# A change to a kernel

A Trainium2 kernel in raw Bass for eight cores. Each change is traced through the code before it is run; then its result is given, and at the end why.

## The inputs

From the reference program:

~~~python
kernel_name = 'mk_seq_preln_d2_jaxref_1024_8b3606'
~~~

The reference program's inputs, by name, type and shape, before any split over the cores:

~~~text
L0_attn_x: float32 [8, 2048, 1024]
L0_attn_Wq: float32 [1024, 1024]
L0_attn_bq: float32 [1024]
L0_attn_Wk: float32 [1024, 1024]
L0_attn_bk: float32 [1024]
L0_attn_Wv: float32 [1024, 1024]
L0_attn_bv: float32 [1024]
L0_attn_Wo: float32 [1024, 1024]
L0_attn_bo: float32 [1024]
L0_attn_decay_params: float32 [16, 2]
L0_attn_mix_weights: float32 [16, 2]
L0_ffn_weight: float32 [1024, 1024]
L0_ffn_bias: float32 [1024]
L1_attn_Wq: float32 [1024, 1024]
L1_attn_bq: float32 [1024]
L1_attn_Wk: float32 [1024, 1024]
L1_attn_bk: float32 [1024]
L1_attn_Wv: float32 [1024, 1024]
L1_attn_bv: float32 [1024]
L1_attn_Wo: float32 [1024, 1024]
L1_attn_bo: float32 [1024]
L1_attn_ln_gamma: float32 [1024]
L1_attn_ln_beta: float32 [1024]
L1_ffn_w_gate: float32 [2816, 1024]
L1_ffn_w_up: float32 [2816, 1024]
L1_ffn_w_down: float32 [1024, 2816]
~~~

## The kernel

This version passes the check below. Parts that the changes do not touch are left out, as marked.

~~~python
import numpy as np
import ml_dtypes
from contextlib import ExitStack
import concourse.bass as bass
import concourse.mybir as mybir
from concourse.bass_utils import run_bass_kernel_spmd
F32 = mybir.dt.float32
BF16 = mybir.dt.bfloat16
F16 = mybir.dt.float16
AF = mybir.ActivationFunctionType
ALU = mybir.AluOpType
AX = mybir.AxisListType
BFNP = ml_dtypes.bfloat16
T = 2048
D = 1024
NT = T // 128
NC = D // 128
NH = 16
NHP = 8
LNEPS = 1e-5
NI = 22
I_DIM = 2816
SB_LOW, SB_END = 16512, 229344
WD_AT = SB_END - (NI * D + 2 * NC * I_DIM) * 2
class Space:
    def __init__(self, nc, prefix, at):
        self.nc, self.prefix, self.at = nc, prefix, at
    def __call__(self, name, shape, dtype):
        size = int(np.prod(shape[1:])) * mybir.dt.size(dtype)
        t = self.nc.alloc_sbuf_tensor_at(self.prefix + name, shape, dtype, offset=self.at)
        self.at += (size + 31) // 32 * 32
        assert self.at <= SB_END, (self.prefix + name, self.at)
        return t
class Tally:
    def __init__(self, nc, name):
        self.sem = nc.alloc_semaphore(name)
        self.n = 0
    def up(self):
        self.n += 1
        return 1
class Common:
    def __init__(self, nc):
# ... lines 43 to 57 left out
        self.qk_in = [[nc.alloc_semaphore(f"qk_weights_in{n}{i}") for i in range(2)] for n in range(2)]
        self.wo_in = [nc.alloc_semaphore(f"wo_in{i}") for i in range(2)]
        self.w_loaded = nc.alloc_semaphore("ffn_weights_in")
def layer_norm_stats(v, x, lst, c, bn, nbn, mean_var):
    for i in range(2):
        v.bn_stats(lst[:, c + 6 * i:c + 6 * i + 6], x[:, i * 512:(i + 1) * 512]).then_inc(bn, 1)
    v.wait_ge(bn, nbn)
    v.bn_aggr(lst[:, c + 12:c + 14], lst[:, c:c + 12]).then_inc(mean_var, 1)
FP8 = mybir.dt.float8e4
U16 = mybir.dt.uint16
ROUND = float(2 ** 22)
def block_scales(v, dv, xg, bm, nblk, qmax, eps):
    v.wait_ge(dv.sem, dv.n)
    v.tensor_reduce(bm[:, 0:nblk].unsqueeze(2), xg, AX.X, ALU.max,
                    apply_absolute_value=True).then_inc(dv.sem, dv.up())
    yield
    v.wait_ge(dv.sem, dv.n)
    v.tensor_scalar(bm[:, nblk:2 * nblk], bm[:, 0:nblk], 1.0 / qmax, eps,
                    ALU.mult, ALU.max).then_inc(dv.sem, dv.up())
    yield
    v.wait_ge(dv.sem, dv.n)
    v.reciprocal(bm[:, 2 * nblk:3 * nblk], bm[:, nblk:2 * nblk]).then_inc(dv.sem, dv.up())
    yield
def quant_fp6(v, dv, x_ap, out_ap, scr, nblk, done, blk=32):
    W = nblk * blk
# ... lines 83 to 99 left out
class Prep:
    def __init__(self, nc, nm, at, jobs, slab, quant, blk):
        sb = Space(nc, nm, at)
        self.units = [(w, s, c, s0, ww) for w, s, nch, width, ww in jobs
                      for c in range(nch) for s0 in range(0, width, ww)]
        self.quant, self.blk, self.i = quant, blk, 0
        self.scr = {k: sb(k, [128, slab], dt)
                    for k, dt in (("q8", FP8),)}
        self.scr["bm"] = sb("bm", [128, 3 * slab // blk], F32)
        self.wch = [sb(f"wch{i}", [128, slab], F32) for i in range(2)]
        self.wqb = [sb(f"wqb{i}", [128, slab], BF16) for i in range(2)]
        self.loaded = [nc.alloc_semaphore(f"{nm}loaded{i}") for i in range(2)]
        self.quantised = nc.alloc_semaphore(nm + "quantised")
        self.stored = [nc.alloc_semaphore(f"{nm}stored{i}") for i in range(2)]
    def load(self, sp, i):
        w, s, c, s0, ww = self.units[i]
        if i >= 2:
            sp.wait_ge(self.quantised, i - 1)
        sp.dma_start(out=self.wch[i % 2][:, 0:ww],
                     in_=w.ap()[c * 128:(c + 1) * 128, s0:s0 + ww]).then_inc(self.loaded[i % 2], 16)
    def sync_units(self, sp, a, b):
        if a == 0:
            self.load(sp, 0)
        for i in range(a, min(b, len(self.units))):
            if i + 1 < len(self.units):
                self.load(sp, i + 1)
            w, s, c, s0, ww = self.units[i]
            sp.wait_ge(self.quantised, i + 1)
            sp.dma_start(out=s.ap()[c * 128:(c + 1) * 128, s0:s0 + ww],
                         in_=self.wqb[i % 2][:, 0:ww]).then_inc(self.stored[i % 2], 16)
    def vector_units(self, v, dv, a, b):
        for i in range(a, min(b, len(self.units))):
            ww = self.units[i][4]
            v.wait_ge(self.loaded[i % 2], 16 * (i // 2 + 1))
            if i >= 1:
                v.wait_ge(self.quantised, i)
            if i >= 2:
                v.wait_ge(self.stored[i % 2], 16 * (i // 2))
            yield from self.quant(v, dv, self.wch[i % 2][:, 0:ww], self.wqb[i % 2][:, 0:ww], self.scr,
                                  ww // self.blk, self.quantised)
    def sync_end(self, sp):
        n = len(self.units)
        sp.wait_ge(self.stored[0], 16 * ((n + 1) // 2))
        sp.wait_ge(self.stored[1], 16 * (n // 2))
class Prep4:
    def __init__(self, nc, nm, at, jobs):
        sb = Space(nc, nm, at)
        self.units = [(w, s, c, s0, ww) for w, s, nch, width, ww in jobs
                      for c in range(nch) for s0 in range(0, width, ww)]
        self.y = [sb(f"y{i}", [128, 1024], F32) for i in range(2)]
        self.q = [sb(f"q{i}", [128, 1024], BF16) for i in range(2)]
        self.mag = [sb(f"mag{i}", [128, 1024], BF16) for i in range(2)]
        self.bm = [sb(f"bm{i}", [128, 192], F32) for i in range(2)]
        self.wch = [sb(f"wch{i}", [128, 1024], F32) for i in range(4)]
        self.wqb = [sb(f"wqb{i}", [128, 1024], BF16) for i in range(4)]
        self.loaded = [nc.alloc_semaphore(f"{nm}loaded{i}") for i in range(4)]
        self.stored = [nc.alloc_semaphore(f"{nm}stored{i}") for i in range(4)]
        self.step = [nc.alloc_semaphore(f"{nm}lane_steps{i}") for i in range(2)]
        self.quantised = nc.alloc_semaphore(nm + "quantised")
    def load(self, sp, i):
        w, s, c, s0, ww = self.units[i]
        if i >= 4:
            sp.wait_ge(self.quantised, i - 3)
        sp.dma_start(out=self.wch[i % 4][:, 0:ww],
                     in_=w.ap()[c * 128:(c + 1) * 128, s0:s0 + ww]).then_inc(self.loaded[i % 4], 16)
    def sync_units(self, sp):
        n = len(self.units)
        for i in range(3):
            self.load(sp, i)
        for i in range(n):
            if i + 3 < n:
                self.load(sp, i + 3)
            w, s, c, s0, ww = self.units[i]
            sp.wait_ge(self.quantised, i + 1)
            sp.dma_start(out=s.ap()[c * 128:(c + 1) * 128, s0:s0 + ww],
                         in_=self.wqb[i % 4][:, 0:ww]).then_inc(self.stored[i % 4], 16)
    def sync_end(self, sp):
        for b in range(4):
            sp.wait_ge(self.stored[b], 16 * len(range(b, len(self.units), 4)))
    def lane(self, v, lane):
        for u in range(lane, len(self.units), 2):
            ww = self.units[u][4]
            nb, k, sem = ww // 16, 7 * (u // 2), self.step[lane]
            y, q, mag, bm, x = self.y[lane], self.q[lane], self.mag[lane], self.bm[lane], self.wch[u % 4]
            xg = x[:, 0:ww].rearrange("p (n i) -> p n i", i=16)
            yg = y[:, 0:ww].rearrange("p (n i) -> p n i", i=16)
            v.wait_ge(self.loaded[u % 4], 16 * (u // 4 + 1))
            if u >= 2:
                v.wait_ge(self.quantised, u - 1)
            v.tensor_reduce(bm[:, 0:nb].unsqueeze(2), xg, AX.X, ALU.max, apply_absolute_value=True).then_inc(sem, 1)
            yield
            v.wait_ge(sem, k + 1)
            v.tensor_scalar(bm[:, 64:64 + nb], bm[:, 0:nb], 1.0 / 6.0, 1e-12, ALU.mult, ALU.max).then_inc(sem, 1)
            yield
            v.wait_ge(sem, k + 2)
            v.reciprocal(bm[:, 128:128 + nb], bm[:, 64:64 + nb]).then_inc(sem, 1)
            yield
            v.wait_ge(sem, k + 3)
            v.tensor_tensor(yg, xg, bm[:, 128:128 + nb].unsqueeze(2).broadcast_to([128, nb, 16]), ALU.mult).then_inc(sem, 1)
            yield
            v.wait_ge(sem, k + 4)
            v.tensor_scalar(mag.bitcast(U16)[:, 0:ww], y.bitcast(U16)[:, 1:2 * ww:2], 0x7F80, 0x0B40,
                            ALU.bitwise_and, ALU.bitwise_or).then_inc(sem, 1)
            yield
            v.wait_ge(sem, k + 5)
            v.scalar_tensor_tensor(out=y[:, 0:ww], in0=mag[:, 0:ww], scalar=1.5 * ROUND, in1=y[:, 0:ww],
                                   op0=ALU.max, op1=ALU.add).then_inc(sem, 1)
            yield
            v.wait_ge(sem, k + 6)
            v.scalar_tensor_tensor(out=q[:, 0:ww], in0=mag[:, 0:ww], scalar=1.5 * ROUND, in1=y[:, 0:ww],
                                   op0=ALU.max, op1=ALU.subtract).then_inc(sem, 1)
            yield
            v.wait_ge(sem, k + 7)
            if u >= 4:
                v.wait_ge(self.stored[u % 4], 16 * (u // 4))
            v.tensor_tensor(self.wqb[u % 4][:, 0:ww].rearrange("p (n i) -> p n i", i=16),
                            q[:, 0:ww].rearrange("p (n i) -> p n i", i=16),
                            bm[:, 64:64 + nb].unsqueeze(2).broadcast_to([128, nb, 16]), ALU.mult).then_inc(self.quantised, 1)
            yield
    def vector_units(self, v):
        lanes = [self.lane(v, 0), self.lane(v, 1)]
        for _ in range(8 * len(self.units) // 2):
            for steps in lanes:
                next(steps, None)
                yield
def advance(steps, n):
    for _ in range(n):
        next(steps, None)
def build_fused():
    nc = bass.Bass("TRN2", target_bir_lowering=False)
    x0 = nc.dram_tensor("x", [T, D], F32, kind="ExternalInput")
    y = nc.dram_tensor("y", [T, D], F32, kind="ExternalOutput")
    x2 = nc.dram_tensor("xs2", [T, D], F32, kind="Internal")
    x3 = nc.dram_tensor("xs3", [T, D], F32, kind="Internal")
    def attn_dram(layer, pre):
        d = {}
        for nm, shape in (("wqT", [D, D]), ("wkT", [D, D]), ("wvT", [D, D]),
                          ("woT", [D, D]), ("bq_pc", [128, NC]), ("bk_pc", [128, NC]),
                          ("bv_row", [1, D]), ("bo_row", [1, D])):
            d[nm] = nc.dram_tensor(pre + nm, shape, F32, kind="ExternalInput")
        if layer == 0:
            d["dpmix"] = nc.dram_tensor(pre + "dpmix", [NH, 4], F32, kind="ExternalInput")
            d["gtab"] = nc.dram_tensor(pre + "gtab", [NH, NG], F16, kind="Internal")
        else:
            d["gb"] = nc.dram_tensor(pre + "gb", [1, 2 * D], F32, kind="ExternalInput")
        return d
    dv = Tally(nc, "vector_steps")
    dA = attn_dram(0, "a0_")
    f0_w = nc.dram_tensor("f0_w", [D, D], F32, kind="ExternalInput")
    f0_b = nc.dram_tensor("f0_b_row", [1, D], F32, kind="ExternalInput")
    f0_stg = nc.dram_tensor("f0_stg", [D, D], BF16, kind="Internal")
    dC = attn_dram(1, "a1_")
    f1_wg = nc.dram_tensor("f1_wg", [I_DIM, D], F32, kind="ExternalInput")
    f1_wu = nc.dram_tensor("f1_wu", [I_DIM, D], F32, kind="ExternalInput")
    f1_wd = nc.dram_tensor("f1_wd", [D, I_DIM], F32, kind="ExternalInput")
    stg_g = nc.dram_tensor("f1_stg_g", [I_DIM, D], BF16, kind="Internal")
    stg_u = nc.dram_tensor("f1_stg_u", [I_DIM, D], BF16, kind="Internal")
    stg_d = nc.dram_tensor("f1_stg_dn", [D, I_DIM], BF16, kind="Internal")
    cm = Common(nc)
    prep = Prep(nc, "p0_", cm.wo_at, [(f0_w, f0_stg, NC, D, D)], D, quant_fp6, 32)
    heads(nc, dv, "a0_", 0, cm, dA, x0, prep)
    rows0(nc, cm, dA, dC, x0, x2, f0_stg, f0_b)
    prep = Prep4(nc, "p1_", SB_END - 42 * 1024, [(f1_wg, stg_g, NI, D, D), (f1_wu, stg_u, NI, D, D),
                                                 (f1_wd, stg_d, NC, I_DIM, 704)])
    heads(nc, dv, "a1_", 1, cm, dC, x2, prep)
    weights = rows1(nc, cm, dC, x2, x3, (stg_g, stg_u, stg_d))
    ffn1(nc, cm, x3, y, stg_d, weights)
    return nc
NSTEP = NHP * 64
NG = 2 * T - 1
PROJECT_AT = [(), (), (0,), (1,), (2, 3), (4,), (5,), (6, 7)]
GROUPS = [(1, 0), (0, 0), (1, 1), (1, 2), (1, 3), (0, 1), (0, 2), (0, 3)]
def heads(nc, dv, pre, layer, cm, dram, x_d, prep):
    ctx = ExitStack()
    sb = Space(nc, pre, cm.rest)
    def ps(name, shape, dtype=F32):
        return ctx.enter_context(nc.psum_tensor(pre + name, shape, dtype))
    def sem(name):
        return nc.alloc_semaphore(pre + name)
    LAG = 3 if layer == 0 else 2
    NE, NM = LAG + 2, 3
    attn, u_fm, v_all, wqk, eye, ones, epsb = cm.attn, cm.u_fm, cm.v_all, cm.wqk, cm.eye, cm.ones, cm.epsb
    bq, bk = sb("bq", [128, NC], F32), sb("bk", [128, NC], F32)
    qkb = [[sb(f"{n}b{i}", [128, T], BF16) for i in range(2)] for n in "qk"]
    ebf = [sb(f"ebf{i}", [128, 1024], BF16) for i in range(NE)]
    lsum, rec = sb("lsum", [128, 512], F32), sb("rec", [128, 512], F32)
    if layer == 0:
        lst = sb("lst", [128, 2 * 16], F32)
        msk = [sb(f"msk{i}", [128, 1024], F32) for i in range(NM)]
        emask = [sb(f"emask{i}", [128, 2 * 4096], F16) for i in range(2)]
        dm = sb("dm", [16, 8], F32)
        dist, gtmp = emask[1].bitcast(F32)[0:16, 0:NG], [msk[n][0:16, :] for n in range(2)]
        gtab = emask[0][0:16, 0:NG]
        a32 = attn.bitcast(F32)
        xt = [a32[:, i * D:(i + 1) * D] for i in range(2)] + [qkb[j][1].bitcast(F32)[:, 0:D] for j in range(2)]
        bvb = a32[:, 2 * D:3 * D]
        ubf = [attn[:, 6 * D + i * D:7 * D + i * D] for i in range(2)]
        wv = attn[:, 8 * D:16 * D]
        assert sb.at <= cm.wo_at
    psS = [ps("psS0", [128, 1024]), ps("psS1", [128, 1024])]
    pA, pB, pj = [ps("pA0", [128, 512]), ps("pA1", [128, 512])], ps("pB", [128, 512]), ps("pj", [128, 512])
    ptr = [pA[0].bitcast(BF16), pB.bitcast(BF16)]
    def pqk(i):
        return pA[1] if i == 1 else pj
    def projecting(g):
        if g < 24:
            return 2 + g // 4, range(2 * (g % 4), 2 * (g % 4) + 2)
        if g < NSTEP - 40:
            return 8 + (g - 24) // 8, PROJECT_AT[g % 8]
        return None, ()
    c_in = sem("consts_in")
    w_in = cm.qk_in[layer]
    qk, qe = sem("qk_projected"), sem("qk_copied")
    sc, ex, pvd = sem("scores"), sem("exps"), sem("pv_done")
    lnd, rc, at = sem("sums_log"), sem("recip"), sem("attn_written")
    if layer == 0:
        bv_in, wv_in, c_one, eye_in = sem("bv_in"), sem("wv_in"), sem("ones_set"), sem("eye_in")
        x_in = [sem(f"x_in{i}") for i in range(4)]
        bn, mv_s, ln_s, rstd_s, u_s = sem("bn"), sem("mean_var"), sem("ln_var"), sem("rstd"), sem("u_written")
        tr, cp = sem("transposed"), sem("u_fm_copied")
        vp, ve = sem("v_projected"), sem("v_copied")
        mk = sem("masked")
        dm_in, dist_in = sem("decays_in"), sem("dist_in")
        mix_v, mix_a = sem("mix_vector"), sem("mix_scalar")
        g_a, g_v, tab_out = sem("decay_exp"), sem("decay_summed"), sem("decays_out")
        em_in = [sem(f"emask_in{i}") for i in range(2)]
    def gpsimd_heads(g):
        if layer == 0:
            g.dma_start(out=wv.rearrange("p (c f) -> p c f", c=NC),
                        in_=dram["wvT"].ap().rearrange("(c p) f -> p c f", p=128)).then_inc(wv_in, 16)
        for hp in range(NHP):
            if hp == 2 and layer == 0:
                prep.sync_units(g, 0, len(prep.units))
                prep.sync_end(g)
                g.dma_start(out=cm.wo[0][:].rearrange("p (c f) -> p c f", c=NC),
                            in_=dram["woT"].ap().rearrange("(c p) f -> p c f", p=128)).then_inc(cm.wo_in[0], 16)
            if hp < 2 and layer == 1:
                continue
            if hp >= 2:
                g.wait_ge(qk, 8 * (hp - 1))
            for j, src in enumerate((dram["wqT"], dram["wkT"])):
                g.dma_start(out=wqk[hp % 2][:, j * D:(j + 1) * D].rearrange("p (c f) -> p c f", c=NC),
                            in_=src.ap().rearrange("(c p) f -> p c f", p=128)
                            [:, :, hp * 128:(hp + 1) * 128]).then_inc(w_in[hp % 2], 16)
        if layer == 1:
            g.wait_ge(qk, 8 * NHP)
            g.dma_start(out=cm.wo[1].rearrange("p (c f) -> p c f", c=NC),
                        in_=dram["woT"].ap().rearrange("(c p) f -> p c f", p=128)).then_inc(cm.wo_in[1], 16)
    def load_emask(sp, hp):
        if hp >= 2:
            sp.wait_ge(mk, 64 * (hp - 1))
        for h2 in range(2):
            h = 2 * hp + h2
            sp.dma_start(out=emask[hp % 2][:, h2 * 4096:h2 * 4096 + 3968],
                         in_=bass.AP(dram["gtab"], h * NG, [[1, 128], [1, 3968]])).then_inc(em_in[hp % 2], 16)
    def sync_heads(sp):
        def load_x(t):
            if t >= 4:
                sp.wait_ge(u_s, t - 3)
            sp.dma_start(out=xt[t % 4], in_=x_d.ap()[t * 128:(t + 1) * 128, :]).then_inc(x_in[t % 4], 16)
        if layer == 0:
            load_x(0)
            sp.dma_start(out=eye[:], in_=cm.eye_d.ap()).then_inc(eye_in, 16)
            for t in range(1, 4):
                load_x(t)
            sp.dma_start(out=dm[:, 0:4], in_=dram["dpmix"].ap()).then_inc(dm_in, 16)
            sp.dma_start(out=bvb, in_=dram["bv_row"].ap().broadcast_to([128, D])).then_inc(bv_in, 16)
            sp.dma_start(out=dist, in_=cm.dist.ap().broadcast_to([16, NG])).then_inc(dist_in, 16)
        sp.dma_start(out=bq[:], in_=dram["bq_pc"].ap()).then_inc(c_in, 16)
        sp.dma_start(out=bk[:], in_=dram["bk_pc"].ap()).then_inc(c_in, 16)
        if layer == 0:
            for t in range(4, NT):
                load_x(t)
            sp.wait_ge(g_v, 4)
            sp.dma_start(out=dram["gtab"].ap(), in_=gtab).then_inc(tab_out, 16)
            sp.wait_ge(tab_out, 16)
            for hp in range(NHP):
                load_emask(sp, hp)
        else:
            prep.sync_units(sp)
            prep.sync_end(sp)
    def vector_heads(v):
        def decays():
            v.wait_ge(dm_in, 16)
            v.tensor_scalar(dm[:, 0:2], dm[:, 0:2], 0.01, 0.9999, ALU.max, ALU.min).then_inc(mix_v, 1)
            v.tensor_reduce(dm[:, 4:5], dm[:, 2:4], AX.X, ALU.max).then_inc(mix_v, 1)
            v.wait_ge(mix_v, 2)
            v.tensor_scalar(dm[:, 2:4], dm[:, 2:4], dm[:, 4:5], None, ALU.subtract).then_inc(mix_v, 1)
        def mix():
            v.wait_ge(mix_a, 2)
            v.tensor_reduce(dm[:, 5:6], dm[:, 2:4], AX.X, ALU.add).then_inc(mix_v, 1)
            v.wait_ge(mix_v, 4)
            v.reciprocal(dm[:, 6:7], dm[:, 5:6]).then_inc(mix_v, 1)
            v.wait_ge(mix_v, 5)
            v.tensor_scalar(dm[:, 2:4], dm[:, 2:4], dm[:, 6:7], 0.125, ALU.mult, ALU.mult).then_inc(mix_v, 1)
        def table(k):
            cw = min(1024, NG - 1024 * k)
            v.wait_ge(g_a, 2 * k + 2)
            v.tensor_tensor(gtab[:, 1024 * k:1024 * k + cw], gtmp[0][:, 0:cw], gtmp[1][:, 0:cw], ALU.add).then_inc(g_v, 1)
        def stats(t):
            v.wait_ge(x_in[t % 4], 16 * (t // 4 + 1))
            if t >= 2:
                v.wait_ge(u_s, t - 1)
            layer_norm_stats(v, xt[t % 4], lst, (t % 2) * 16, bn, 2 * t + 2, mv_s)
        def normalise(t):
            c0 = (t % 2) * 16
            v.wait_ge(rstd_s, t + 1)
            if t >= 2:
                v.wait_ge(tr, t - 1)
            v.tensor_scalar(ubf[t % 2], xt[t % 4], lst[:, c0 + 12:c0 + 13], lst[:, c0 + 14:c0 + 15],
                            ALU.subtract, ALU.mult).then_inc(u_s, 1)
        def v_copy(t):
            if t == 0:
                v.wait_ge(bv_in, 16)
            v.wait_ge(vp, t + 1)
            v.tensor_tensor(v_all[:, t * D:(t + 1) * D], psS[t % 2][:], bvb, ALU.add).then_inc(ve, 1)
        if layer == 0:
            v.memset(epsb[:], LNEPS).then_inc(c_one, 1)
            v.memset(ones[:], 1.0).then_inc(c_one, 1)
            units = prep.vector_units(v, dv, 0, len(prep.units))
            stats(0)
            for t in range(NT):
                if t + 1 < NT:
                    stats(t + 1)
                normalise(t)
                if t >= 2:
                    v_copy(t - 2)
                if t == 4:
                    decays()
                if t == 5:
                    mix()
                if 7 <= t < 11:
                    table(t - 7)
                if t >= 3:
                    advance(units, 6)
            v_copy(NT - 2)
            v_copy(NT - 1)
            for _ in units:
                pass
        def weigh(b):
            v.wait_ge(rc, b + 1)
            v.tensor_mul(attn[:, (b // 4) * T + (b % 4) * 512:(b // 4) * T + (b % 4 + 1) * 512],
                         pA[b % 2][:], rec[:]).then_inc(at, 1)
        def qk_copy(i):
            hp, (j, ts) = i // 8, GROUPS[i % 8]
            v.wait_ge(qk, i + 1)
            if hp >= 2:
                v.wait_ge(sc, 64 * (hp - 1))
            v.tensor_scalar(qkb[j][hp % 2][:, ts * 512:(ts + 1) * 512], pqk(i)[:],
                            (bq, bk)[j][:, hp:hp + 1], None, ALU.add).then_inc(qe, 1)
        if layer == 0:
            for g in range(NSTEP):
                hp, qb, kc = g // 64, g // 16 % 4, g % 16
                if g % 64 == 0:
                    v.wait_ge(em_in[hp % 2], 32 * (hp // 2 + 1))
                c0 = (T - 1) + qb * 512 - kc * 128
                m3 = msk[g % NM][:].rearrange("p (h w) -> p h w", h=2)
                p3 = psS[g % 2][:].rearrange("p (h w) -> p h w", h=2)
                em = emask[hp % 2][:]
                e3 = bass.AP(em.tensor, em.offset + 4094 - c0, [em.ap[0], [4096, 2], [-1, 512]])
                v.wait_ge(sc, g + 1)
                if g >= NM:
                    v.wait_ge(ex, g - NM + 1)
                v.tensor_tensor(m3, p3, e3, ALU.mult).then_inc(mk, 1)
                if kc == 2 and g >= 16:
                    weigh(g // 16 - 1)
        else:
            v.wait_ge(c_in, 32)
            qk_copy(0)
            qk_copy(1)
            units = prep.vector_units(v)
            for h in range(64):
                advance(units, 2)
                if h % 2 == 0 and h >= 2:
                    weigh(h // 2 - 1)
                if h < 3:
                    advance(units, 3)
                    qk_copy(2 + 2 * h)
                    advance(units, 5)
                    qk_copy(3 + 2 * h)
                else:
                    advance(units, 8)
                    if h < 59:
                        qk_copy(5 + h)
            for _ in units:
                pass
        weigh(31)
    def scalar_heads(s):
        def rstd(t):
            c0 = (t % 2) * 16
            s.wait_ge(mv_s, t + 1)
            s.activation(out=lst[:, c0 + 15:c0 + 16], in_=lst[:, c0 + 13:c0 + 14], func=AF.Ln, bias=epsb[:, 0:1]).then_inc(ln_s, 1)
            s.wait_ge(ln_s, t + 1)
            s.activation(out=lst[:, c0 + 14:c0 + 15], in_=lst[:, c0 + 15:c0 + 16], func=AF.Exp,
                         scale=np.float32(-0.5)).then_inc(rstd_s, 1)
        def u_copy(t):
            s.wait_ge(tr, t + 1)
            s.activation(out=u_fm[:].rearrange("p (c w) -> p c w", c=NC)[:, :, t * 128:(t + 1) * 128],
                         in_=ptr[t % 2][:].rearrange("p (c w) -> p c w", c=NC), func=AF.Identity,
                         bias=np.float32(0.0)).then_inc(cp, 1)
        def qk_copy(i):
            hp, (j, ts) = i // 8, GROUPS[i % 8]
            s.wait_ge(qk, i + 1)
            if hp >= 2:
                s.wait_ge(sc, 64 * (hp - 1))
            s.activation(out=qkb[j][hp % 2][:, ts * 512:(ts + 1) * 512], in_=pqk(i)[:], func=AF.Identity,
                         bias=(bq, bk)[j][:, hp:hp + 1]).then_inc(qe, 1)
        def table(k):
            cw = min(1024, NG - 1024 * k)
            if k == 0:
                s.wait_ge(dist_in, 16)
            else:
                s.wait_ge(g_v, k)
            for n in range(2):
                s.activation(out=gtmp[n][:, 0:cw], in_=dist[:, 1024 * k:1024 * k + cw], func=AF.Exp, scale=dm[:, n:n + 1],
                             bias=dm[:, 2 + n:3 + n]).then_inc(g_a, 1)
        if layer == 0:
            s.wait_ge(c_one, 1)
            rstd(0)
            for t in range(NT):
                if t + 1 < NT:
                    rstd(t + 1)
                u_copy(t)
                if t == 4:
                    s.wait_ge(mix_v, 3)
                    s.activation(out=dm[:, 0:2], in_=dm[:, 0:2], func=AF.Ln).then_inc(mix_a, 1)
                    s.activation(out=dm[:, 2:4], in_=dm[:, 2:4], func=AF.Exp).then_inc(mix_a, 1)
                if t == 6:
                    s.wait_ge(mix_v, 6)
                    s.activation(out=dm[:, 2:4], in_=dm[:, 2:4], func=AF.Ln).then_inc(mix_a, 1)
                    s.wait_ge(mix_a, 3)
                if 7 <= t < 11:
                    table(t - 7)
        s.wait_ge(c_in, 32)
        if layer == 0:
            for i in range(2):
                qk_copy(i)
        def recip(b):
            s.wait_ge(pvd, 16 * (b + 1))
            s.activation(out=lsum[:], in_=pB[:], func=AF.Ln).then_inc(lnd, 1)
            s.wait_ge(lnd, b + 1)
            if b:
                s.wait_ge(at, b)
            s.activation(out=rec[:], in_=lsum[:], func=AF.Exp, scale=np.float32(-1.0)).then_inc(rc, 1)
        for g in range(NSTEP):
            if g >= NE:
                s.wait_ge(pvd, g - NE + 1)
            if layer == 0:
                s.wait_ge(mk, g + 1)
                s.activation(out=ebf[g % NE][:], in_=msk[g % NM][:], func=AF.Exp).then_inc(ex, 1)
                i, cs = projecting(g)
                if NC - 1 in cs:
                    qk_copy(i)
            else:
                s.wait_ge(sc, g + 1)
                s.activation(out=ebf[g % NE][:], in_=psS[g % 2][:], func=AF.Exp,
                             scale=np.float32(0.125)).then_inc(ex, 1)
            if g % 16 == 0 and g >= 16:
                recip(g // 16 - 1)
        recip(31)
    def tensor_heads(pe):
        def transposes(t):
            if t == 0:
                pe.wait_ge(eye_in, 16)
            pe.wait_ge(u_s, t + 1)
            if t >= 2:
                pe.wait_ge(cp, t - 1)
            for c in range(NC):
                inst = pe.transpose(ptr[t % 2][:, c * 128:(c + 1) * 128], ubf[t % 2][:, c * 128:(c + 1) * 128], eye[:])
            inst.then_inc(tr, 1)
        def v_project(t):
            if t == 0:
                pe.wait_ge(wv_in, 16)
            pe.wait_ge(cp, t + 1)
            if t >= 2:
                pe.wait_ge(ve, t - 1)
            for half in range(2):
                for c in range(NC):
                    inst = pe.matmul(psS[t % 2][:, half * 512:(half + 1) * 512],
                                     u_fm[:, c * T + t * 128:c * T + (t + 1) * 128],
                                     wv[:, c * D + half * 512:c * D + half * 512 + 512], start=(c == 0), stop=(c == NC - 1))
            inst.then_inc(vp, 1)
        def qk_project(i, c):
            hp, (j, ts) = i // 8, GROUPS[i % 8]
            if c == 0:
                if i % 8 == 0:
                    pe.wait_ge(w_in[hp % 2], 32 * (hp // 2 + 1))
                if i >= 2:
                    pe.wait_ge(qe, i)
            w0, u = j * D + c * 128, u_fm[:, c * T + ts * 512:c * T + (ts + 1) * 512]
            pe.matmul(pqk(i)[0:64, :], wqk[hp % 2][:, w0:w0 + 64], u, start=(c == 0), stop=(c == NC - 1),
                      tile_position=(0, 0))
            inst = pe.matmul(pqk(i)[64:128, :], wqk[hp % 2][:, w0 + 64:w0 + 128], u, start=(c == 0), stop=(c == NC - 1),
                             tile_position=(0, 64))
            if c == NC - 1:
                inst.then_inc(qk, 1)
        if layer == 0:
            transposes(0)
            for t in range(NT):
                if t + 1 < NT:
                    transposes(t + 1)
                v_project(t)
            pe.wait_ge(ve, NT)
            pe.wait_ge(c_one, 2)
        for i in range(2):
            for c in range(NC):
                qk_project(i, c)
        scores_read = mk if layer == 0 else ex
        q_need = {0: 2, 4: 3, 8: 4, 12: 5, 16: 6, 32: 7, 48: 8}
        def scores(g):
            hp, qb, kc = g // 64, g // 16 % 4, g % 16
            qsl, ksl = slice(qb * 512, (qb + 1) * 512), slice(kc * 128, (kc + 1) * 128)
            q, k = qkb[0][hp % 2], qkb[1][hp % 2]
            if g % 64 in q_need:
                pe.wait_ge(qe, 8 * hp + q_need[g % 64])
            if g >= 2:
                pe.wait_ge(scores_read, g - 1)
            pe.matmul(psS[g % 2][:, 0:512], k[0:64, ksl], q[0:64, qsl], start=True, stop=True, tile_position=(0, 0))
            pe.matmul(psS[g % 2][:, 512:1024], k[64:128, ksl], q[64:128, qsl], start=True, stop=True,
                      tile_position=(64, 0)).then_inc(sc, 1)
        def weighted(g):
            hp, b, kc = g // 64, g // 16, g % 16
            vb = kc * D + hp * 128
            e, first, last = ebf[g % NE], kc == 0, kc == NT - 1
            pe.wait_ge(ex, g + 1)
            if first and b >= 2:
                pe.wait_ge(at, b - 1)
            pe.matmul(pA[b % 2][0:64, :], v_all[:, vb:vb + 64], e[:, 0:512], start=first, stop=last, tile_position=(0, 0))
            pe.matmul(pA[b % 2][64:128, :], v_all[:, vb + 64:vb + 128], e[:, 512:1024], start=first, stop=last,
                      tile_position=(0, 64))
            if first and b:
                pe.wait_ge(lnd, b)
            pe.matmul(pB[0:64, :], ones[:, 0:64], e[:, 0:512], start=first, stop=last, tile_position=(0, 0))
            pe.matmul(pB[64:128, :], ones[:, 0:64], e[:, 512:1024], start=first, stop=last,
                      tile_position=(0, 64)).then_inc(pvd, 1)
        for g in range(NSTEP + LAG):
            if g < NSTEP:
                scores(g)
                i, cs = projecting(g)
                for c in cs:
                    qk_project(i, c)
            if g >= LAG:
                weighted(g - LAG)
    with nc.Block() as block:
        block.sync(sync_heads)
        block.gpsimd(gpsimd_heads)
        block.vector(vector_heads)
        block.scalar(scalar_heads)
        block.tensor(tensor_heads)
    ctx.close()
def rows0(nc, cm, dA, dC, x_d, y_d, stg, fb_d):
    ctx = ExitStack()
    sb = Space(nc, "r0_", cm.rest)
    def ps(name, shape, dtype=F32):
        return ctx.enter_context(nc.psum_tensor("r0_" + name, shape, dtype))
    def sem(name):
        return nc.alloc_semaphore("r0_" + name)
    attn, u_fm, v_all, eye, ones, wo = cm.attn, cm.u_fm, cm.v_all, cm.eye, cm.ones, cm.wo[0]
    wf, wv = sb("wf", [128, NC * D], BF16), sb("wv", [128, NC * D], BF16)
    bvb = sb("bvb", [128, D], F32)
    fbr = sb("fbr", [1, D], BF16)
    lsta = sb("lsta", [128, 2 * 16], F32)
    lstb = cm.lst
    xt = [sb(f"xt{i}", [128, D], F32) for i in range(4)]
    u32 = sb("u32", [128, D], F32)
    q8, bm = sb("q8", [128, D], FP8), sb("bm", [128, 3 * 32], F32)
    xqb, xqT = [sb(f"xqb{i}", [128, D], BF16) for i in range(2)], [sb(f"xqT{i}", [128, D], BF16) for i in range(2)]
    ub = [sb(f"ub{i}", [128, D], BF16) for i in range(3)]
    assert sb.at <= cm.wo_at
    po, pf, pv = ps("po", [128, 1024]), ps("pf", [128, 1024]), ps("pv", [128, 1024])
    pxq, pu = ps("pxq", [128, 1024], BF16), ps("pu", [128, 1024], BF16)
    wf_in, wv_in, row_in, bv_in = sem("wf_in"), sem("wv_in"), sem("rows_in"), sem("bv_in")
    x_in, st = [sem(f"x_in{i}") for i in range(4)], [sem(f"stored{i}") for i in range(4)]
    om, oa, bna, mva, rsa, ua = sem("projected"), sem("added"), sem("bn"), sem("mean_var"), sem("rstd"), sem("u")
    q, tq, cq = Tally(nc, "r0_quant"), sem("xq_transposed"), sem("xq_copied")
    xq = sem("quantised")
    fm, fa, bnb, mvb, rsb, ubs = sem("ffn"), sem("ffn_added"), sem("bn1"), sem("mean_var1"), sem("rstd1"), sem("u1")
    tu, cu, vm, vc = sem("u1_transposed"), sem("u1_copied"), sem("v_projected"), sem("v_copied")
    small = Tally(nc, "r0_scalar_steps")
    def sync_r0(sp):
        def load(t):
            if t >= 4:
                sp.wait_ge(st[t % 4], 16 * (t // 4))
            sp.dma_start(out=xt[t % 4][:], in_=x_d.ap()[t * 128:(t + 1) * 128, :]).then_inc(x_in[t % 4], 16)
# ... lines 684 to 698 left out
    def gpsimd_r0(g):
        g.dma_start(out=cm.bo[0][:], in_=dA["bo_row"].ap()).then_inc(row_in, 16)
        g.dma_start(out=fbr[:], in_=fb_d.ap()).then_inc(row_in, 16)
        g.dma_start(out=cm.bo[1][:], in_=dC["bo_row"].ap()).then_inc(row_in, 16)
        g.dma_start(out=wv[:].rearrange("p (c f) -> p c f", c=NC),
                    in_=dC["wvT"].ap().rearrange("(c p) f -> p c f", p=128)).then_inc(wv_in, 16)
        for hp in range(2):
            for j, src in enumerate((dC["wqT"], dC["wkT"])):
                g.dma_start(out=cm.wqk[hp][:, j * D:(j + 1) * D].rearrange("p (c f) -> p c f", c=NC),
                            in_=src.ap().rearrange("(c p) f -> p c f", p=128)
                            [:, :, hp * 128:(hp + 1) * 128]).then_inc(cm.qk_in[1][hp], 16)
# ... lines 710 to 753 left out
        def rstd(lst, c, out):
            s.activation(out=lst[:, c:c + 1], in_=lst[:, c + 13:c + 14], func=AF.Ln, bias=cm.epsb[:, 0:1]).then_inc(small.sem, small.up())
            s.wait_ge(small.sem, small.n)
            s.activation(out=lst[:, c + 14:c + 15], in_=lst[:, c:c + 1], func=AF.Exp, scale=np.float32(-0.5)).then_inc(small.sem, small.up())
            s.activation(out=lst[:, c + 1:c + 2], in_=lst[:, c + 12:c + 13], func=AF.Copy, scale=np.float32(-1.0)).then_inc(small.sem, small.up())
            s.wait_ge(small.sem, small.n)
            s.activation(out=lst[:, c + 15:c + 16], in_=lst[:, c + 1:c + 2], func=AF.Copy, scale=lst[:, c + 14:c + 15]).then_inc(out, 1)
# ... lines 761 to 857 left out
def rows1(nc, cm, dram, x_d, y_d, stgs):
    ctx = ExitStack()
    sb = Space(nc, "r1_", SB_LOW + 8192 + NHP * T * 2 + NC * D * 2)
    def ps(name, shape, dtype=F32):
        return ctx.enter_context(nc.psum_tensor("r1_" + name, shape, dtype))
    def sem(name):
        return nc.alloc_semaphore("r1_" + name)
# ... lines 865 to 880 left out
        def load(t):
            if t >= 3:
                sp.wait_ge(st[t % 3], 16 * (t // 3))
            sp.dma_start(out=xt[t % 3][:], in_=x_d.ap()[t * 128:(t + 1) * 128, :]).then_inc(x_in[t % 3], 16)
        def weights(i):
            w, stg, c, n = chunks[i]
            sp.dma_start(out=w[:, c * n:(c + 1) * n], in_=stg.ap()[:, c * 128:(c + 1) * 128],
                         transpose=True).then_inc(cm.w_loaded, 16)
# ... lines 889 to 902 left out
    def gpsimd_r1(g):
        g.wait_ge(gb_in, 16)
        for t in range(NT):
            g.wait_ge(us, t + 1)
            g.tensor_tensor(xt[t % 3][:], xt[t % 3][:], gb[:, D:2 * D], ALU.add).then_inc(xb, 1)
    def vector_r1(v):
        def finish(t):
            c = (t % 2) * 16
            v.wait_ge(rs, t + 1)
            v.wait_ge(zs, t + 1)
            v.wait_ge(xb, t + 1)
            v.scalar_tensor_tensor(out=xt[t % 3][:], in0=yv[t % 2][:], scalar=lst2[:, c + 14:c + 15], in1=xt[t % 3][:],
                                   op0=ALU.mult, op1=ALU.add).then_inc(xo, 1)
# ... lines 916 to 932 left out
        def u(t):
            c = t * 16
            s.wait_ge(x_in[t % 3], 16 * (t // 3 + 1))
            if t >= 2:
                s.wait_ge(xo, t - 1)
            s.activation(out=yv[t % 2][:], in_=xt[t % 3][:], func=AF.Identity, scale=lst[:, c + 14:c + 15],
                         bias=lst[:, c + 15:c + 16]).then_inc(us, 1)
# ... lines 940 to 948 left out
    def tensor_r1(pe):
        pe.wait_ge(cm.wo_in[1], 16)
        for t in range(NT):
            if t >= 2:
                pe.wait_ge(ya, t - 1)
            for fs in range(2):
                fsl = slice(fs * 512, (fs + 1) * 512)
                for g in range(NHP):
                    pe.matmul(po[t % 2][:, fsl], attn[:, g * T + t * 128:g * T + (t + 1) * 128],
                              wo[:, g * D + fs * 512:g * D + (fs + 1) * 512], start=(g == 0), stop=False)
                inst = pe.matmul(po[t % 2][:, fsl], ones[0:1, :], cm.bo[1][0:1, fsl], start=False, stop=True)
            inst.then_inc(om, 1)
# ... lines 961 to 966 left out
    ctx.close()
    return wdT, wgT, wuT, first_down
ISL = [(k * 512, min((k + 1) * 512, I_DIM)) for k in range(6)]
NK = len(ISL)
LT = 4
def ffn1_order():
# ... lines 973 to 979 left out
    for m in range(NT * NK + LT):
# ... lines 981 to 983 left out
        if k in (4, 5) and t + 1 < NT:
            groups.append(("x", t + 1, k - 4))
    return pieces, {p: n for n, p in enumerate(pieces)}, {p: n for n, p in enumerate(groups)}
def ffn1(nc, cm, x_d, y_d, stg_d, weights):
    ctx = ExitStack()
    sb = Space(nc, "f1_", SB_LOW + 8192)
    def ps(name, shape, dtype=F32):
        return ctx.enter_context(nc.psum_tensor("f1_" + name, shape, dtype))
    def sem(name):
        return nc.alloc_semaphore("f1_" + name)
    NQ = 8
# ... lines 995 to 1020 left out
    def width(p):
        return 512 if p[0] == "x" else ISL[p[2]][1] - ISL[p[2]][0]
    def load(sp, t):
        if t >= 3:
            sp.wait_ge(st[t % 3], 16 * (t // 3))
        sp.dma_start(out=xt[t % 3][:], in_=x_d.ap()[t * 128:(t + 1) * 128, :]).then_inc(x_in[t % 3], 16)
# ... lines 1027 to 1040 left out
        def rstd_mean(t):
            c = (t % 2) * 16
            g.wait_ge(var, t + 1)
            g.tensor_tensor(lst[:, c + 15:c + 16], lst[:, c + 14:c + 15], mh[:], ALU.pow).then_inc(rstd, 1)
            g.wait_ge(rstd, t + 1)
            g.tensor_scalar(lst[:, c + 14:c + 15], lst[:, c + 12:c + 13], lst[:, c + 15:c + 16], -1.0,
                            ALU.mult, ALU.mult).then_inc(nmr, 1)
        def out(n):
            w = width(pieces[n])
            g.wait_ge(nq, n + 1)
            if n >= NQ:
                g.wait_ge(tr, group[pieces[n - NQ]] + 1)
            g.tensor_tensor(qb[n % NQ][:, 0:w].rearrange("p (b i) -> p b i", i=16),
                            qv[n % 2][:, 0:w].rearrange("p (b i) -> p b i", i=16),
                            bm[n % 4][:, 32:32 + w // 16].unsqueeze(2).broadcast_to([128, w // 16, 16]),
                            ALU.mult).then_inc(qs, 1)
# ... lines 1057 to 1068 left out
    def vector_f1(v):
        def stats(t):
            c = (t % 2) * 16
            v.wait_ge(x_in[t % 3], 16 * (t // 3 + 1))
            if t >= 2:
                v.wait_ge(xs, 2 * t - 2)
            for i in range(2):
                v.bn_stats(lst[:, c + 6 * i:c + 6 * i + 6], xt[t % 3][:, i * 512:(i + 1) * 512]).then_inc(bn, 1)
            v.wait_ge(bn, 2 * t + 2)
            v.bn_aggr(lst[:, c + 12:c + 14], lst[:, c:c + 12]).then_inc(mean_var, 1)
            v.wait_ge(mean_var, t + 1)
            v.tensor_scalar_add(lst[:, c + 14:c + 15], lst[:, c + 13:c + 14], LNEPS).then_inc(var, 1)
        def add(t):
            v.wait_ge(dn, NK * (t + 1))
            v.tensor_add(xt[t % 3][:], pd[:], xt[t % 3][:]).then_inc(ad, 1)
        def front_source(n):
            what, t, k = pieces[n]
            w = width(pieces[n])
            if what == "h":
                m = NK * t + k
                if n >= 2:
                    v.wait_ge(ys, n - 1)
                v.wait_ge(um, m + 1)
                v.wait_ge(sil, m + 1)
                v.tensor_tensor(src[n % 2][:, 0:w], pu[m % 2][:, 0:w], sg[m % 2][:, 0:w], ALU.mult).then_inc(sw, 1)
        def front_max(n):
            what, t, k = pieces[n]
            w = width(pieces[n])
            if what == "h":
                v.wait_ge(sw, NK * t + k + 1)
            else:
                v.wait_ge(xs, 2 * t + k + 1)
            if n >= 4:
                v.wait_ge(qs, n - 3)
            v.tensor_reduce(bm[n % 4][:, 0:w // 16].unsqueeze(2), src[n % 2][:, 0:w].rearrange("p (b i) -> p b i", i=16),
                            AX.X, ALU.max, apply_absolute_value=True).then_inc(rd, 1)
        def front_scale(n):
            nb = width(pieces[n]) // 16
            v.wait_ge(rd, n + 1)
            v.tensor_scalar(bm[n % 4][:, 32:32 + nb], bm[n % 4][:, 0:nb], 1.0 / 6.0, 1e-12,
                            ALU.mult, ALU.max).then_inc(scl, 1)
        def front_recip(n):
            nb = width(pieces[n]) // 16
            v.wait_ge(scl, n + 1)
            v.reciprocal(bm[n % 4][:, 64:64 + nb], bm[n % 4][:, 32:32 + nb]).then_inc(rcp, 1)
        def scaled(n):
            w = width(pieces[n])
            v.wait_ge(rcp, n + 1)
            if n >= 2:
                v.wait_ge(ts, n - 1)
            v.tensor_tensor(yv[n % 2][:, 0:w].rearrange("p (b i) -> p b i", i=16),
                            src[n % 2][:, 0:w].rearrange("p (b i) -> p b i", i=16),
                            bm[n % 4][:, 64:64 + w // 16].unsqueeze(2).broadcast_to([128, w // 16, 16]),
                            ALU.mult).then_inc(ys, 1)
        def back_sum(n):
            w = width(pieces[n])
            v.wait_ge(ab, n + 1)
            if n >= 1:
                v.wait_ge(nq, n)
            v.scalar_tensor_tensor(out=tv[:, 0:w], in0=av[n % 2][:, 0:w], scalar=1.5 * ROUND, in1=yv[n % 2][:, 0:w],
                                   op0=ALU.max, op1=ALU.add).then_inc(ts, 1)
        def back_round(n):
            w = width(pieces[n])
            v.wait_ge(ts, n + 1)
            if n >= 2:
                v.wait_ge(qs, n - 1)
            v.scalar_tensor_tensor(out=qv[n % 2][:, 0:w], in0=av[n % 2][:, 0:w], scalar=1.5 * ROUND, in1=tv[:, 0:w],
                                   op0=ALU.max, op1=ALU.subtract).then_inc(nq, 1)
        N = len(pieces)
# ... lines 1138 to 1174 left out
        def magnitude(n):
            w = width(pieces[n])
            s.wait_ge(ys, n + 1)
            if n >= 2:
                s.wait_ge(nq, n - 1)
            s.activation(out=av[n % 2][:, 0:w], in_=yv[n % 2][:, 0:w], func=AF.Abs, scale=np.float32(ROUND)).then_inc(ab, 1)
        def silu(m):
            t, k = m // NK, m % NK
            w = ISL[k][1] - ISL[k][0]
            s.wait_ge(gm, m + 1)
            if m >= 2:
                s.wait_ge(sw, m - 1)
            s.activation(out=sg[m % 2][:, 0:w], in_=pg[m % 2][:, 0:w], func=AF.Silu).then_inc(sil, 1)
        def x_source(n):
            what, t, k = pieces[n]
            c = (t % 2) * 16
            if n >= 2:
                s.wait_ge(ys, n - 1)
            s.wait_ge(nmr, t + 1)
            s.activation(out=src[n % 2][:], in_=xt[t % 3][:, k * 512:(k + 1) * 512], func=AF.Identity,
                         scale=lst[:, c + 15:c + 16], bias=lst[:, c + 14:c + 15]).then_inc(xs, 1)
        def copy_x(t, half):
            e = group[("x", t, half)]
            s.wait_ge(tr, e + 1)
            if t >= 2:
                s.wait_ge(um, NK * (t - 1))
            s.activation(out=xqT[t % 2][:, half * 512:(half + 1) * 512], in_=ptr[e % 2][:, 0:512], func=AF.Identity,
                         bias=np.float32(0.0)).then_inc(ev, 1)
        def copy_h(m):
            p = ("h", m // NK, m % NK)
            e, w = group[p], width(p)
            s.wait_ge(tr, e + 1)
            if m >= 3:
                s.wait_ge(dn, m - 2)
            s.activation(out=hqT[m % 3][:, 0:w], in_=ptr[e % 2][:, 0:w], func=AF.Identity,
                         bias=np.float32(0.0)).then_inc(ev, 1)
# ... lines 1211 to 1234 left out
        def transposes(p):
            e, n = group[p], at[p]
            pe.wait_ge(qs, n + 1)
            if e >= 2:
                pe.wait_ge(ev, e - 1)
            for c in range(width(p) // 128):
                inst = pe.transpose(ptr[e % 2][:, c * 128:(c + 1) * 128], qb[n % NQ][:, c * 128:(c + 1) * 128], eye[:])
            inst.then_inc(tr, 1)
# ... lines 1243 to 1293 left out
def _attn_host_inputs(Wq, bq, Wk, bk, Wv, bv, Wo, bo):
    d = {}
    d["wqT"] = np.ascontiguousarray(Wq.T)
    d["wkT"] = np.ascontiguousarray(Wk.T)
    d["wvT"] = np.ascontiguousarray(Wv.T)
    d["woT"] = np.ascontiguousarray(Wo.T)
    d["bq_pc"] = np.ascontiguousarray(bq.reshape(NC, 128).T)
    d["bk_pc"] = np.ascontiguousarray(bk.reshape(NC, 128).T)
    d["bv_row"] = np.ascontiguousarray(bv.reshape(1, D))
    d["bo_row"] = np.ascontiguousarray(bo.reshape(1, D))
    return d
_progs = {}
def _get_prog(name, builder):
    if name not in _progs:
        _progs[name] = builder()
    return _progs[name]
def kernel(L0_attn_x, L0_attn_Wq, L0_attn_bq, L0_attn_Wk, L0_attn_bk,
           L0_attn_Wv, L0_attn_bv, L0_attn_Wo, L0_attn_bo,
# ... lines 1312 to 1339 left out
    res = run_bass_kernel_spmd(
        ncF, [dict(ins, x=np.ascontiguousarray(x[b])) for b in cores],
        core_ids=cores)
    return np.stack([np.asarray(res.results[b]["y"]) for b in cores],
                    axis=0).astype(np.float32)
~~~

## The check

Each version is built for the chip and then run in the instruction-level simulator with its race detector on. The run must end, and the outputs must be finite and agree with the reference within bounds. A version can fail by a data race, a semaphore race, a deadlock, NaN or inf, wrong values, a read of memory that it has not written, or a refusal by the build. The simulator fills memory that was never written with NaN and refuses most reads of bytes that still belong to an earlier tile.

## Change 1, to the kernel above

~~~diff
--- before.py
+++ after.py
@@ -302,9 +302,12 @@
     def pqk(i):
         return pA[1] if i == 1 else pj
     def projecting(g):
-        if g < 24:
-            return 2 + g // 4, range(2 * (g % 4), 2 * (g % 4) + 2)
-        if g < NSTEP - 40:
+        if g < 2:
+            return 2, range(4 * g, 4 * g + 4)
+        if g < 22:
+            c = 2 * ((g - 2) % 4)
+            return 3 + (g - 2) // 4, range(c, c + 2)
+        if 24 <= g < NSTEP - 40:
             return 8 + (g - 24) // 8, PROJECT_AT[g % 8]
         return None, ()
     c_in = sem("consts_in")
@@ -470,13 +473,14 @@
             units = prep.vector_units(v)
             for h in range(64):
                 advance(units, 2)
+                if h < 3:
+                    qk_copy(2 + 2 * h)
                 if h % 2 == 0 and h >= 2:
                     weigh(h // 2 - 1)
                 if h < 3:
-                    advance(units, 3)
-                    qk_copy(2 + 2 * h)
                     advance(units, 5)
                     qk_copy(3 + 2 * h)
+                    advance(units, 3)
                 else:
                     advance(units, 8)
                     if h < 59:
~~~

### Trace

1. The hunks.
- `projecting(g)`: group i=2 goes to g=0..1 with four c each, groups 3..7 to g=2..21 with two c each, and g=22,23 get nothing. From g=24 on nothing changes. It affects PSUM `pj`, semaphores `qk` and `qe`, and the tensor loop of both layers. The scalar loop of layer 0 also calls it.
- `vector_heads`, layer 1: for h<3, `qk_copy(2 + 2 * h)` moves ahead of `weigh`, and three `advance` steps move behind `qk_copy(3 + 2 * h)`. It touches `qkb`, `pj`, `qe` and the prep lanes.

2. Coverage of the new schedule. g=0 gives i=2, c=0..3; g=1 gives i=2, c=4..7; g=2..5 give i=3; 6..9 i=4; 10..13 i=5; 14..17 i=6; 18..21 i=7 (19//4=4, so 3+4). g=24 gives i=8, PROJECT_AT[0]=(). Every group gets c=0..7 once and in order, so start and stop flags remain well formed.

3. Is `pj` overwritten before it is copied? `if i >= 2: pe.wait_ge(qe, i)` at c=0 covers it: group 2 needs qe 2, which `scores(0)` has also asked for, and group 3 needs qe 3. `pA[1]` was used by i=1, and its copy is included in qe 2, long before `weighted(16)`. The data order holds.

4. Do the scores get their q and k in time? `q_need` asks qe 3 at g=4, 4 at g=8, 5 at g=12, 6 at g=16, 7 at 32, 8 at 48. The last chunks of groups 2..7 are issued at g=1, 5, 9, 13, 17, 21, each earlier than its need.

5. Layer 0, first trips, with copies made by ScalarE: `if NC - 1 in cs: qk_copy(i)`. Copies now fall at scalar g=1 (i=2), 5 (i=3), 9 (i=4), 13 (i=5), 17 (i=6), 21 (i=7). The tensor queue at g=2 meets qe 3; scalar g=1 needs mk 2 and qk 3, both coming from tensor work at g≤1. At g=6 it meets qe 4; scalar g=5 needs pvd 1 (`weighted(0)`, tensor g=3), mk 6 and qk 4. These trips run.

6. Layer 0 around g=16, where ScalarE also calls `recip`. Does the new copy position clash with it? ScalarE at g=16 does its exp; `projecting(16)` gives i=6, c=2*(14%4)=4, so chunks 4 and 5 and no copy. Next comes `if g % 16 == 0 and g >= 16: recip(g // 16 - 1)`, that is `recip(0)`, beginning with `s.wait_ge(pvd, 16 * (b + 1))`, pvd 16. ScalarE's copy of group 6 lies at g=17, behind that wait.

7. Who raises pvd to 16? `weighted(g)` raises it once per call, so the sixteenth is `weighted(15)`. With `LAG = 3 if layer == 0 else 2`, the tensor loop calls it at g=18. The order there is `scores(g)`, then the `qk_project(i, c)` loop, then `weighted(g - LAG)`.

8. Tensor queue at g=18. `scores(18)` waits mk 17, which VectorE raises at its own g=16, needing ex 14; this is met. Then `projecting(18)` gives i=3+16//4=7, c=0, so `pe.wait_ge(qe, 7)`. Copies 0..5 have run, qe=6. The seventh is copy 6 at scalar g=17. So TensorE waits on qe 7 before `weighted(15)`, and ScalarE waits on pvd 16 (pvd is 15 after `weighted(14)` at g=17) before copy 6. Neither can move.

9. Could anything else raise qe in layer 0? VectorE's `qk_copy(0)` stands in the `else` branch for layer 1 only; layer 0's vector loop has none. Could the queues pass each other's waits? The Trainium skill's overview gives each engine its own instruction stream, synchronised only through semaphores; the tensor page limits its reordering to LDWEIGHTS pulled ahead, with MATMULs in program order. So `weighted(15)` cannot complete ahead of the wait.

10. Cross-check with the old numbers: group 6 occupied g=16..19 and group 7 began at g=20. At g=18 the chunks were c=4,5 of group 6 with no qe wait, so `weighted(15)` ran and freed `recip(0)`. The earlier copy of group 5 stood at g=15, before `recip(0)`. Starting groups two steps sooner places the c=0 wait of group 7 on the critical step.

11. Layer 1 hunk: VectorE makes those copies, so step 8's cycle takes another form there. At h=2, `qk_copy(6)` now precedes `weigh(0)`; qk 7 comes at tensor g=17, needing no `at`, since TensorE first asks `at` at b=2. Copy 7 follows `weigh(0)` and needs rc 1; pvd 16 comes at tensor g=17 with LAG 2, before group 7 is begun at g=18. That part closes. The three moved `advance` steps keep 10 per h and their own waits.

12. Lines left out (such as `quant_fp6`) do not touch qe or pvd of `heads`, both made by its local `sem` and used only in printed closures. The layer 0 cycle between `pe.wait_ge(qe, 7)` and `s.wait_ge(pvd, 16)` holds on every schedule and precedes any output. No earlier race turned up, so the forecast is a deadlock in the first layer.

Verdict before the run: it deadlocks (chance of passing: 3 in 100).

### Result

The version deadlocked.

~~~text
DeadlockException: Deadlock detected!
simulate(): machine quiescent with 5 timeline(s) still parked — deadlock:
  Core 0: ACT waits for PE, PE waits for ACT.
  Core 0: ACT is stuck at I-2303 (EventSemaphore, just before kernel.py:543): a0_pv_done (Sem118) is 15 and must be >= 16. PE I-4823 (Matmult, kernel.py:637) would add 1, but comes 9 instructions after I-4814, where PE is stuck; 496 more instructions would add to it.
  Core 0: PE is stuck at I-4814 (EventSemaphore, just before kernel.py:594): a0_qk_copied (Sem115) is 6 and must be >= 7. ACT I-2311 (Activation, kernel.py:509) would add 1, but comes 8 instructions after I-2303, where ACT is stuck; 57 more instructions would add to it.
  Core 0: SP is stuck at I-125 (EventSemaphore, just before kernel.py:356): a0_masked (Sem139) is 19 and must be >= 64. DVE I-581 (TensorTensor, kernel.py:466) would add 1, but comes 4 instructions after I-577, where DVE is stuck; 492 more instructions would add to it.
  Core 0: PL is stuck at I-183 (EventSemaphore, just before kernel.py:344): a0_qk_projected (Sem114) is 7 and must be >= 8. PE I-4855 (Matmult, kernel.py:596) would add 1, but comes 41 instructions after I-4814, where PE is stuck; 56 more instructions would add to it.
  Core 0: DVE is stuck at I-577 (EventSemaphore, just before kernel.py:444): a0_recip (Sem120) is 0 and must be >= 1. ACT I-2306 (Activation, kernel.py:547) would add 1, but comes 3 instructions after I-2303, where ACT is stuck; 31 more instructions would add to it.
~~~

## Trying a fix

Step 8 holds: PE, stuck at a0_qk_copied 6 of 7, is group 7's start at g=18; ACT, stuck at a0_pv_done 15 of 16, is recip(0), ahead of copy 6. Only group 7 must start after weighted(15), hence at g=19; groups 2 to 6 can keep their earlier places.

~~~diff
--- before.py
+++ after.py
@@ -305,7 +305,9 @@
         if g < 2:
             return 2, range(4 * g, 4 * g + 4)
-        if g < 22:
+        if g < 18:
             c = 2 * ((g - 2) % 4)
             return 3 + (g - 2) // 4, range(c, c + 2)
+        if 19 <= g < 23:
+            return 7, range(2 * (g - 19), 2 * (g - 19) + 2)
         if 24 <= g < NSTEP - 40:
             return 8 + (g - 24) // 8, PROJECT_AT[g % 8]
~~~

At g=18 TensorE now reaches weighted(15) without waiting for qe; pvd 16 frees recip(0), then copy 6 raises qe to 7 for g=19. Group 7 ends at g=22, ahead of group 8 and of the need at g=48. Later copies at g=31, 47 and so on precede their recip. In layer 1, copy 6 still needs only qk 7 from g=17. The remaining risk is a fault in layer 1, which the first run never reached. Chance of passing: 93 in 100.

The patched version passed the check.

The run confirms that layer 0 gets past the cycle and that the whole program, layer 1 included, passes the check; the patched version was not run on a chip. The patch cures the fault. It gives up one step in both layers, though only layer 0 had the cycle: group 7 starts at g=19 instead of g=18 and ends at g=22. The moved copies and `advance` steps in layer 1 passed only together with it.

## Why change 1 failed

The deciding rule is from the code: each of the two waits stands ahead of the increment that the other needs. The passing kernel was protected because group 7 began at g=20, after `weighted(15)` at g=18. By the Trainium skill's account of separate instruction streams and in-order matmuls, a chip would hang too (not run).

The trace in hindsight. Steps 6, 7 and 8 decided it and hold: their counts agree with the message. Step 10 rightly found group 7 beginning at g=20 in the passing kernel. Step 11 closed the layer 1 hunk, and the patched version keeps that hunk and passes; it begins group 7 at g=19, though, so its run does not test step 11's count with group 7 at g=18, which rests on the code alone. The cycle itself rested on no left-out line: `heads` is printed whole.

To carry over. When work is moved earlier on one in-order queue, check each wait it carries against the increments that queue still owes, here the `qe` wait at c=0 against `weighted(15)` that `recip(0)` needs before the copy can run.
